# A change to a kernel

A Trainium2 kernel in Tile for eight cores. Each change is traced through the code before it is run; then its result is given, and at the end why.

## The inputs

From the reference program:

~~~python
kernel_name = 'mk_seq_postln_d2_jaxref_r8_027044'
~~~

The reference program's inputs, by name, type and shape, before any split over the cores:

~~~text
L0_attn_hidden_states: bfloat16 [8, 256, 128]
L0_attn_Wq: bfloat16 [256, 128]
L0_attn_Wk: bfloat16 [256, 128]
L0_attn_Wv: bfloat16 [1024, 128]
L0_attn_Wo: bfloat16 [128, 1024]
L0_attn_g_weight: bfloat16 [64]
L0_ffn_gate_w: bfloat16 [2, 128]
L0_ffn_w1: bfloat16 [2, 128, 512]
L0_ffn_b1: bfloat16 [2, 512]
L0_ffn_w2: bfloat16 [2, 512, 128]
L0_ffn_b2: bfloat16 [2, 128]
L0_ffn_sw1: bfloat16 [128, 512]
L0_ffn_sb1: bfloat16 [512]
L0_ffn_sw2: bfloat16 [512, 128]
L0_ffn_sb2: bfloat16 [128]
L1_attn_W_qkv: bfloat16 [128, 384]
L1_attn_W_o: bfloat16 [128, 128]
L1_ffn_Wg: bfloat16 [8, 128]
L1_ffn_W1: bfloat16 [8, 256, 128]
L1_ffn_W2: bfloat16 [8, 256, 128]
L1_ffn_W3: bfloat16 [8, 128, 256]
~~~

## The kernel

This version passes the check below. Lines that stand in the diff are not repeated here, as marked.

~~~python
import numpy as np
from concourse.mybir import DependencyClass, DependencyInfo, DependencyReason
from concourse import mybir
import concourse.bass as bass
F32 = mybir.dt.float32
F16 = mybir.dt.float16
F32R = mybir.dt.float32r
BF16 = mybir.dt.bfloat16
AF = mybir.ActivationFunctionType
# ... lines 10 to 18 stand in the diff
        "L1_ffn_W1": (ALL8, None, None),
        "L1_ffn_W2": (ALL8, None, None),
        "L1_ffn_W3": (ALL8, None, None),
    }
def _consts():
    import ml_dtypes
    bf = ml_dtypes.bfloat16
    p = np.arange(128)[:, None]
    c = np.arange(128)[None, :]
    ident = (p == c)
    ind = np.zeros((128, 256), np.float32)
    ind[:64, 128] = 1.0 / 256
    ind[64:, 129] = 1.0 / 256
    pm = np.zeros((128, 2), np.float32)
    par = (np.arange(128) % 32) // 16
    pm[:, 0] = par == 0
    pm[:, 1] = par == 1
    cum = np.where(c >= p, 1.0, 0.0).astype(bf)
    ca = np.concatenate([ident.astype(bf), pm.view(bf), cum, np.ones((128, 128), bf)], 1)
    m01 = np.where(c >= p, 1.0, 0.0).astype(np.float16)
    ch = np.concatenate([ident.astype(np.float16), m01], 1)
    selb = np.zeros((128, 4, 128), np.float32)
    for g in range(3):
        for cc in range(4):
            selb[32 * g + cc, cc, :] = 1.0
    cb = np.concatenate([ind, np.ones((128, 128), np.float32), selb.reshape(128, -1)], 1).astype(bf)
    gsel = np.zeros((128, 4, 128), np.float16)
    for rg in range(4):
        gsel[rg * 2, rg, :64] = 0.5
        gsel[rg * 2 + 1, rg, 64:] = 0.5
    kmask = np.zeros((128, 4, 128), np.float16)
    for j in range(4):
        kmask[(np.arange(128) % 32) // 8 == j, j, :] = 1.0
    onez = np.zeros((128, 4, 32), np.float16)
    for j in range(4):
        onez[:, j, 8 * j:8 * j + 8] = 1.0
    cg = np.concatenate([gsel.reshape(128, -1), kmask.reshape(128, -1), onez.reshape(128, -1)], 1)
    i = np.arange(128) % 8
    theta = 1.0 / (10000.0 ** ((i % 4) / 4.0))
    ang = np.arange(256)[None, :] * theta[:, None]
    C = np.cos(ang)
    Sn = np.sin(ang) * np.where(i < 4, -1.0, 1.0)[:, None]
    cf = np.concatenate([ident, C, Sn], 1).astype(np.float32)
    return ca, ch, cb, cg, cf
def kernel(tc, ins, outs):
    from contextlib import ExitStack
    nc = tc.nc
    out = outs[0]
    ca, ch, cb, cg, cf = _consts()
    ca_d = nc.inline_tensor(ca, name="cst_a")
    ch_d = nc.inline_tensor(ch, name="cst_h")
    cb_d = nc.inline_tensor(cb, name="cst_b")
    cg_d = nc.inline_tensor(cg, name="cst_g")
    cf_d = nc.inline_tensor(cf, name="cst_f")
# ... lines 73 to 85 stand in the diff
        CA = S([128, 388], BF16, "CA")
# ... lines 87 to 93 stand in the diff
        wv = S([128, 8, 128], BF16, "wv")
        wo = S([128, 1024], BF16, "wo")
        w1n = S([128, 2, 128], BF16, "w1n")
        w2n = S([128, 2, 128], BF16, "w2n")
        w3n = S([128, 256], BF16, "w3n")
        wf1 = S([128, 3, 512], BF16, "wf1")
        wf2 = S([128, 3, 4, 128], BF16, "wf2")
        wqkv = S([128, 384], BF16, "wqkv")
        wo1 = S([128, 128], BF16, "wo1")
        wgn = S([8, 128], BF16, "wgn")
        gb = S([128, 64], BF16, "gb")
        gwb = S([128, 2], BF16, "gwb")
        brow = S([128, 128], BF16, "brow")
        b2r = S([128, 128], BF16, "b2r")
        nc.sync.dma_start(out=xb[:], in_=I["L0_attn_hidden_states"][0].rearrange("(t p) d -> p t d", p=128))
        nc.scalar.dma_start(out=CA[:], in_=ca_d[:, :])
        nc.sync.dma_start(out=wk[:], in_=I["L0_attn_Wk"].rearrange("(c p) d -> p c d", p=128))
        nc.scalar.dma_start(out=wq[:], in_=I["L0_attn_Wq"].rearrange("(c p) d -> p c d", p=128))
        nc.sync.dma_start(out=wv[:, 0:4], in_=I["L0_attn_Wv"].rearrange("(c p) d -> p c d", p=128)[:, 0:4])
        nc.scalar.dma_start(out=wv[:, 4:8], in_=I["L0_attn_Wv"].rearrange("(c p) d -> p c d", p=128)[:, 4:8])
# ... lines 114 to 119 stand in the diff
        nc.sync.dma_start(out=wo[:], in_=I["L0_attn_Wo"][:, :])
        nc.gpsimd.dma_start(out=gwb[:], in_=I["L0_ffn_gate_w"].rearrange("e d -> d e"))
        nc.sync.dma_start(out=w1n[:], in_=I["L1_ffn_W1"][0].rearrange("(p c) d -> p c d", c=2))
        nc.sync.dma_start(out=w2n[:], in_=I["L1_ffn_W2"][0].rearrange("(p c) d -> p c d", c=2))
        nc.sync.dma_start(out=w3n[:], in_=I["L1_ffn_W3"][0])
        for e in range(2):
            nc.gpsimd.dma_start(out=brow[32 * e:32 * e + 4, :], in_=I["L0_ffn_b1"][e].rearrange("(c p) -> c p", c=4))
# ... lines 127 to 133 stand in the diff
        for e in range(2):
            nc.sync.dma_start(out=wf2[:, e], in_=I["L0_ffn_w2"][e].rearrange("(c p) d -> p c d", c=4))
# ... lines 136 to 141 stand in the diff
        m01 = CH[:, 128:256]
        cum = CA[:, 132:260]
        allone = CA[:, 260:388]
        indb = CB[:, 0:256]
        onesb = CB[:, 256:384]
        selb = CB[:, 384:896]
# ... lines 148 to 180 stand in the diff
        pq = PB(0, [128, 2, 256])
        pk = PB(1, [128, 2, 256])
        for c in range(2):
# ... lines 184 to 204 stand in the diff
            for hh in range(2):
# ... lines 206 to 215 stand in the diff
        every = [S([128, 8, 128], BF16, f"every{t}") for t in range(2)]
        wloc = S([128, 768], BF16, "wloc")
        cc = es.enter_context(tc.collective(replica_groups=[list(range(8))],
                                            shared_outs=[wall[:], every[0][:], every[1][:]], sems=3))
# ... lines 220 to 277 stand in the diff
        outt = [S([128, 128], BF16, f"outt{t}") for t in range(2)]
        last_exp = {}
# ... lines 280 to 352 stand in the diff
                p = PB(t, [128, 512])
                mm(p[:], brow[32 * g:32 * g + 32, :], selb[32 * g:32 * g + 32, :], start=True, stop=False,
                   skip_group_check=True)
# ... lines 356 to 511 stand in the diff
            yield
            h2(1)
            h1(3)
            silu(3)
            acc = PB(t, [128, 128])
            mm(acc[:], id32, x32[:], start=True, stop=False)
            w3(0)
            yield
            h2(2)
            w3(1)
            yield
            h2(3)
# ... lines 524 to 533 stand in the diff
        def step(t):
            try:
                labels[t].add(next(gens[t]))
                return True
# ... lines 538 to 544 stand in the diff
        l0_v(1)
        step(1)
        prep_wo()
        step(0)
        step(1)
        step(0)
        step(1)
        prep_experts()
        prep_small()
        step(1)
        prep_wg()
        while "kv" not in labels[0]:
            step(0)
            step(1)
        while "ffn1" not in labels[0] or "ffn1" not in labels[1]:
            if "ffn1" not in labels[0]:
                step(0)
            if "ffn1" not in labels[1]:
                step(1)
        live = [True, True]
        while any(live):
            for t in range(2):
# ... lines 567 to 573 stand in the diff
~~~

## The check

Each version is built for the chip and then run in the instruction-level simulator with its race detector on. The run must end, and the outputs must be finite and agree with the reference within bounds. A version can fail by a data race, a semaphore race, a deadlock, NaN or inf, wrong values, a read of memory that it has not written, or a refusal by the build. The simulator fills memory that was never written with NaN and refuses most reads of bytes that still belong to an earlier tile. Tile gives a tile its slot at its first write; tiles of one tag take their slots in the order in which the code first writes them, while other ready work may be reordered; a deadlock over slots is found when the kernel is built.

## Change 1, to the kernel above

~~~diff
--- before.py
+++ after.py
@@ -10,9 +10,166 @@
 ALU = mybir.AluOpType
 AX = mybir.AxisListType
 EPS = 1e-5
-NWARM = 300
+FILL = 0.7
 SC = float(1.0 / np.sqrt(8.0))
 ALL8 = ("core_a", "core_b", "hbm")
+class Op:
+    __slots__ = ("eng", "dur", "calls", "outs", "ins", "preds", "succs", "prio", "idx", "lat")
+ESZ = {F32: 4, F32R: 4, F16: 2, BF16: 2}
+def _box(ap):
+    ps_, pn = ap.ap[0]
+    sz = ESZ[ap.dtype]
+    p0, f0 = divmod(ap.offset, ps_) if ps_ else (0, ap.offset)
+    ext = sum((n - 1) * st for st, n in ap.ap[1:])
+    return ap.tensor.name, p0, p0 + pn, f0 * sz, (f0 + ext + 1) * sz
+def _psum(ap):
+    return ap.tensor.name.startswith("bank")
+def _n(ap):
+    return int(np.prod([n for _, n in ap.ap[1:]]))
+class Recorder:
+    LAT = {"PE": 200, "ACT": 170, "DVE": 170, "Pool": 170, "SP": 0}
+    def __init__(self, tc, nc):
+        self.tc, self.nc = tc, nc
+        self.ops, self.open = [], None
+        self.avail, self.dummy = {}, None
+    def add(self, eng, dur, call, outs, ins, lat=None):
+        if self.open is not None and eng == "PE":
+            o = self.open
+            if o.calls:
+                o.dur += dur
+                o.calls.append(call)
+                o.outs += outs
+                o.ins += ins
+                return
+        else:
+            o = Op()
+        o.eng, o.dur, o.calls, o.outs, o.ins = eng, dur, [call], list(outs), list(ins)
+        o.lat = self.LAT[eng] if lat is None else lat
+        o.idx = len(self.ops)
+        self.ops.append(o)
+    def group(self):
+        rec = self
+        class Group:
+            def __enter__(self):
+                rec.open = Op()
+                rec.open.calls = []
+            def __exit__(self, *a):
+                rec.open = None
+        return Group()
+    def table(self, name):
+        self.add("ACT", 1283, lambda: self.nc.scalar.preload_act_table_set(name), ["table"], [], 0)
+    def send(self, k, dst, src, cc):
+        def call():
+            inc = cc.remote_dma_broadcast_einops(dst, src, remote_sem=cc.sems[k], repeat="R p f -> S p R f")
+            cc.wait_inc(cc.sems[k], inc, acquire=[dst])
+        self.add("Pool", 1000, call, [dst], [src], 5500 if k == 0 else 1000)
+    def proxy(self, eng):
+        rec = self
+        real = {"PE": self.nc.tensor, "ACT": self.nc.scalar, "DVE": self.nc.vector, "Pool": self.nc.gpsimd,
+                "SP": self.nc.sync}[eng]
+        class Proxy:
+            def __getattr__(self, name):
+                f = getattr(real, name)
+                def call(*a, **kw):
+                    aps = [x for x in [*a, *kw.values()] if hasattr(x, "tensor") and hasattr(x, "ap")]
+                    out, ins = aps[0], aps[1:]
+                    rec.add(eng, rec.cost(eng, name, out, ins), lambda: f(*a, **kw),
+                            [] if eng == "SP" else [out], ins + (["table"] if eng == "ACT" else []))
+                return call
+        return Proxy()
+    def cost(self, eng, name, out, ins):
+        ptr = sum(_n(x) == 1 and x.dtype == F32 for x in ins[1:])
+        if eng == "PE":
+            lhs, rhs = (ins[0], ins[1]) if name == "matmul" else (ins[1], ins[0])
+            n = _n(rhs) if name == "matmul" else 128
+            conc = 4 if lhs.ap[0][1] <= 32 or _n(lhs) <= 32 else 2 if _n(lhs) == 64 else 1
+            return (n * 0.516 + (66 if lhs.dtype == F32R else 0)) / conc
+        if eng == "ACT":
+            return (51 if _psum(ins[0]) else 93) + 0.833 * _n(out) + 93 * ptr
+        if eng == "DVE":
+            if name == "memset":
+                return 60 + 0.5 * _n(out)
+            small = all(ESZ[x.dtype] == 2 for x in [out, *ins] if _n(x) > 1)
+            ps = any(_psum(x) for x in ins)
+            n = _n(ins[0]) if name in ("bn_stats", "max") else _n(out)
+            f = 1.04
+            if small:
+                f = 0.52 if ps or name == "tensor_tensor" else 0.26
+                if name == "scalar_tensor_tensor":
+                    f = 1.04
+            return 65 + f * n + 60 * ptr
+        if eng == "Pool":
+            if _n(out) == 1:
+                return 500 if name == "tensor_tensor" else 175
+            return 95 + (2.0 if name == "tensor_tensor" else 0.9) * _n(out)
+        return 400
+    def link(self):
+        hist = {}
+        for o in self.ops:
+            preds = {}
+            def need(p, data):
+                if p is o:
+                    return
+                if p.eng == o.eng:
+                    w = 0 if o.eng == "PE" or not data else 130
+                else:
+                    w = p.lat if data else 60
+                preds[p] = max(preds.get(p, 0), w)
+            touched = [(k, (ap, 0, 128, 0, 1 << 20) if isinstance(ap, str) else _box(ap))
+                       for k, aps in (("r", o.ins), ("w", o.outs)) for ap in aps]
+            for k, x in touched:
+                bank = x[0].startswith("bank")
+                for p, pk, y in hist.get(x[0], ()):
+                    if k == "r" and pk == "r":
+                        continue
+                    hit = x[1] < y[2] and y[1] < x[2] and x[3] < y[4] and y[3] < x[4]
+                    if hit or (bank and k == "w"):
+                        need(p, pk == "w")
+            for k, x in touched:
+                hist.setdefault(x[0], []).append((o, k, x))
+            o.preds, o.succs = preds, {}
+        for o in self.ops:
+            for p, w in o.preds.items():
+                p.succs[o] = w
+        for o in reversed(self.ops):
+            o.prio = o.dur + max([w + s.prio for s, w in o.succs.items()], default=0)
+    def start0(self, o):
+        return max([self.avail.get(x.tensor.name, 0) for x in o.ins if not isinstance(x, str)] + [0])
+    def schedule(self):
+        self.link()
+        free = {"PE": 800, "ACT": 1600, "DVE": 300, "Pool": 5400, "SP": 7000}
+        ready = {o: self.start0(o) for o in self.ops}
+        left = {o: len(o.preds) for o in self.ops}
+        cand = [o for o in self.ops if not left[o]]
+        order, when = [], {}
+        while cand:
+            est = {o: max(free[o.eng], ready[o]) for o in cand}
+            first = min(cand, key=lambda o: (est[o], -o.prio))
+            lim = est[first] + 60
+            best = max((o for o in cand if o.eng == first.eng and est[o] <= lim), key=lambda o: (o.prio, -o.idx))
+            cand.remove(best)
+            t0 = est[best]
+            order.append((t0, free[best.eng], best))
+            when[best] = t0
+            end = t0 + best.dur
+            free[best.eng] = end
+            for s, w in best.succs.items():
+                ready[s] = max(ready[s], end + w)
+                left[s] -= 1
+                if not left[s]:
+                    cand.append(s)
+        assert len(order) == len(self.ops)
+        self.span = max(free.values())
+        order.sort(key=lambda x: x[0])
+        return order
+    def emit(self):
+        with self.tc.manual_schedule():
+            for t0, was, o in self.schedule():
+                if o.eng == "PE" and t0 - was > 200 and t0 > 1500:
+                    for _ in range(int((t0 - was - 100) * FILL / 66)):
+                        self.dummy()
+                for c in o.calls:
+                    c()
 def input_shard_spec():
     return {
         "L0_attn_hidden_states": (ALL8, None, None),
@@ -73,13 +230,21 @@
     I = {k: v[:] for k, v in ins.items()}
     with ExitStack() as es:
         sb = es.enter_context(tc.sbuf_pool(name="sb", bufs=1))
-        psT = [es.enter_context(tc.psum_pool(name=f"psT{t}", bufs=3 + t)) for t in range(2)]
-        psD = es.enter_context(tc.psum_pool(name="psD", bufs=1))
+        ps = es.enter_context(tc.psum_pool(name="ps", bufs=1))
+        bank = [ps.tile([128, 512], F32, name=f"bank{i}") for i in range(8)]
+        turn = [0, 0]
+        R = Recorder(tc, nc)
+        V, ACT, G, T, SP = R.proxy("DVE"), R.proxy("ACT"), R.proxy("Pool"), R.proxy("PE"), R.proxy("SP")
         def S(shape, dt, name):
             return sb.tile(shape, dt, name=name)
         def PB(t, shape, dt=F32):
-            return psT[t].tile(shape, dt, name=f"pb{t}", tag="pb")
-        mm = nc.tensor.matmul
+            b = bank[turn[0] % 3] if t == 0 else bank[3 + turn[1] % 4]
+            turn[t] += 1
+            n = int(np.prod(shape[1:]))
+            ap = b[:] if dt == F32 else b[:].bitcast(dt)
+            ap = ap[0:shape[0], 0:n]
+            return ap.rearrange("p (a b) -> p a b", a=shape[1]) if len(shape) == 3 else ap
+        mm = T.matmul
         def bc3(ap, k):
             return ap.unsqueeze(1).broadcast_to([ap.shape[0], k, ap.shape[-1]])
         nc.scalar.preload_act_table_set("natural_log_exp_and_others")
@@ -87,7 +252,8 @@
         CH = S([128, 256], F16, "CH")
         CB = S([128, 896], BF16, "CB")
         CG = S([128, 1152], F16, "CG")
-        CF = S([128, 640], F32, "CF")
+        CF = S([128, 512], F32, "CF")
+        CI = S([128, 128], F32, "CI")
         xb = S([128, 2, 128], BF16, "xb")
         wq = S([128, 2, 128], BF16, "wq")
         wk = S([128, 2, 128], BF16, "wk")
@@ -114,6 +280,7 @@
         nc.sync.dma_start(out=CH[:], in_=ch_d[:, :])
         nc.sync.dma_start(out=CB[:], in_=cb_d[:, :])
         nc.sync.dma_start(out=CG[:], in_=cg_d[:, :])
+        nc.sync.dma_start(out=CI[:], in_=cf_d[:, 0:128])
         nc.gpsimd.memset(brow[:], 0.0)
         nc.gpsimd.memset(b2r[:], 0.0)
         nc.gpsimd.dma_start(out=gb[:], in_=I["L0_attn_g_weight"].unsqueeze(0).broadcast_to([128, 64]))
@@ -127,7 +294,7 @@
         nc.gpsimd.dma_start(out=brow[64:68, :], in_=I["L0_ffn_sb1"].rearrange("(c p) -> c p", c=4))
         nc.sync.dma_start(out=wf1[:, 2, :], in_=I["L0_ffn_sw1"][:, :])
         nc.sync.dma_start(out=wf1[:, 0:2, :], in_=I["L0_ffn_w1"].rearrange("e d h -> d e h"))
-        nc.sync.dma_start(out=CF[:], in_=cf_d[:, :])
+        nc.sync.dma_start(out=CF[:], in_=cf_d[:, 128:640])
         nc.gpsimd.dma_start(out=b2r[0:2, :], in_=I["L0_ffn_b2"][:, :])
         nc.gpsimd.dma_start(out=b2r[2:3, :], in_=I["L0_ffn_sb2"].unsqueeze(0))
         nc.sync.dma_start(out=wf2[:, 2], in_=I["L0_ffn_sw2"].rearrange("(c p) d -> p c d", c=4))
@@ -136,6 +303,10 @@
         nc.sync.dma_start(out=wqkv[:], in_=I["L1_attn_W_qkv"][:, :])
         nc.sync.dma_start(out=wo1[:], in_=I["L1_attn_W_o"][:, :])
         nc.sync.dma_start(out=wgn[:], in_=I["L1_ffn_Wg"][:, :])
+        R.avail = {k[:].tensor.name: v for k, v in (
+            (xb, 2800), (CA, 3200), (wk, 3600), (wq, 4050), (wv, 5700), (CH, 5800), (CB, 6600), (CG, 7400), (CI, 7800),
+            (gb, 5000), (wo, 8600), (gwb, 6000), (w1n, 8800), (w2n, 9000), (w3n, 9200), (wf1, 10500), (brow, 7500),
+            (b2r, 8000), (CF, 11400), (wf2, 13600), (wqkv, 13900), (wo1, 14100), (wgn, 14300))}
         idb = CA[:, 0:128]
         pm = CA[:, 128:132].bitcast(F32)
         id16 = CH[:, 0:128]
@@ -148,33 +319,30 @@
         gsel0 = CG[:, 0:512].rearrange("p (j m) -> p j m", j=4)
         kmask = CG[:, 512:1024].rearrange("p (j m) -> p j m", j=4)
         onez = CG[:, 1024:1152].rearrange("p (j m) -> p j m", j=4)
-        id32 = CF[:, 0:128].bitcast(F32R)
-        rC = CF[:, 128:384].rearrange("p (t n) -> p t n", t=2)
-        rS = CF[:, 384:640].rearrange("p (t n) -> p t n", t=2)
+        id32 = CI[:].bitcast(F32R)
+        rC = CF[:, 0:256].rearrange("p (t n) -> p t n", t=2)
+        rS = CF[:, 256:512].rearrange("p (t n) -> p t n", t=2)
         mhalf = S([128, 1], F32, "mhalf")
-        nc.vector.memset(mhalf[:], -0.5)
+        V.memset(mhalf[:], -0.5)
         epsc = S([128, 1], F32, "epsc")
-        nc.vector.memset(epsc[:], EPS)
+        V.memset(epsc[:], EPS)
         vz = S([128, 2, 4, 160], F16, "vz")
-        nc.vector.memset(vz[:], 0.0)
+        V.memset(vz[:], 0.0)
         warm = S([128, 256], BF16, "warm")
-        nc.vector.memset(warm[:], 0.0)
-        wps = psD.tile([128, 512], F32, name="wps")
-        with tc.high_priority(offset=-100000):
-            for _ in range(NWARM):
-                mm(wps[:, 0:128], warm[:, 0:128], warm[:, 128:256], start=True, stop=True)
+        V.memset(warm[:], 0.0)
+        R.dummy = lambda: nc.tensor.matmul(bank[7][:, 0:128], warm[:, 0:128], warm[:, 128:256], start=True, stop=True)
         px = PB(0, [128, 8, 128], BF16)
         for t in range(2):
-            nc.tensor.transpose(px[:, t, :], xb[:, t, :], idb)
+            T.transpose(px[:, t, :], xb[:, t, :], idb)
         pw = PB(1, [128, 8, 128], BF16)
         for c in range(2):
-            nc.tensor.transpose(pw[:, 2 + c, :], wk[:, c, :], idb)
+            T.transpose(pw[:, 2 + c, :], wk[:, c, :], idb)
         for c in range(2):
-            nc.tensor.transpose(pw[:, c, :], wq[:, c, :], idb)
+            T.transpose(pw[:, c, :], wq[:, c, :], idb)
         xT = S([128, 2, 128], BF16, "xT")
-        nc.vector.tensor_copy(xT[:], px[:, 0:2, :])
+        V.tensor_copy(xT[:], px[:, 0:2, :])
         wqkT = S([128, 4, 128], BF16, "wqkT")
-        nc.vector.tensor_copy(wqkT[:], pw[:, 0:4, :])
+        V.tensor_copy(wqkT[:], pw[:, 0:4, :])
         xTf = xT[:].rearrange("p t n -> p (t n)")
         qT = S([128, 2, 256], F16, "qT")
         kEO = S([128, 2, 2, 256], F16, "kEO")
@@ -184,21 +352,21 @@
             mm(pk[:, c, :], wqkT[:, 2 + c, :], xTf, start=True, stop=True)
         for c in range(2):
             mm(pq[:, c, :], wqkT[:, c, :], xTf, start=True, stop=True)
-        nc.scalar.copy(qT[:], pq[:])
-        nc.vector.tensor_scalar(kEO[:, 0], pk[:], pm[:, 0:1], None, ALU.mult)
-        nc.vector.tensor_scalar(kEO[:, 1], pk[:], pm[:, 1:2], None, ALU.mult)
+        ACT.copy(qT[:], pq[:])
+        V.tensor_scalar(kEO[:, 0], pk[:], pm[:, 0:1], None, ALU.mult)
+        V.tensor_scalar(kEO[:, 1], pk[:], pm[:, 1:2], None, ALU.mult)
         pv_ = PB(0, [128, 8, 128], BF16)
         for c in range(8):
-            nc.tensor.transpose(pv_[:, c, :], wv[:, c, :], idb)
+            T.transpose(pv_[:, c, :], wv[:, c, :], idb)
         wvT = S([128, 8, 128], BF16, "wvT")
-        nc.vector.tensor_copy(wvT[:], pv_[:])
+        V.tensor_copy(wvT[:], pv_[:])
         pc = PB(1, [128, 2, 128])
         mm(pc[:, 0, :], xb[:, 0, :], cum, start=True, stop=True)
         mm(pc[:, 1, :], xb[:, 0, :], allone, start=True, stop=False)
         mm(pc[:, 1, :], xb[:, 1, :], cum, start=False, stop=True)
         xc = S([128, 2, 128], F32R, "xc")
         wvTr = S([128, 8, 128], F32R, "wvTr")
-        nc.gpsimd.tensor_copy(wvTr[:], wvT[:])
+        G.tensor_copy(wvTr[:], wvT[:])
         v0 = S([128, 2, 1024], F16, "v0")
         A = {}
         def l0_v(kt):
@@ -206,10 +374,10 @@
                 pp = PB(1, [128, 512])
                 mm(pp[:], xT[:, kt, :], wvT[:].rearrange("p c e -> p (c e)")[:, hh * 512:(hh + 1) * 512],
                    start=True, stop=True)
-                nc.vector.tensor_copy(v0[:, kt, hh * 512:(hh + 1) * 512], pp[:])
+                V.tensor_copy(v0[:, kt, hh * 512:(hh + 1) * 512], pp[:])
         gsel = S([128, 4, 2, 64], F32R, "gsel")
         woT = S([128, 8, 128], F32R, "woT")
-        nc.gpsimd.tensor_tensor(gsel[:].rearrange("p j a e -> p (j a) e"),
+        G.tensor_tensor(gsel[:].rearrange("p j a e -> p (j a) e"),
                                     gsel0.rearrange("p j (a e) -> p (j a) e", a=2),
                                     bc3(gb[:], 8), ALU.mult)
         wall = S([128, 8, 768], BF16, "wall")
@@ -220,58 +388,57 @@
         def prep_wo():
             pw = PB(0, [128, 8, 128], BF16)
             for c in range(8):
-                nc.tensor.transpose(pw[:, c, :], wo[:, c * 128:(c + 1) * 128], idb)
-            nc.scalar.copy(woT[:], pw[:])
+                T.transpose(pw[:, c, :], wo[:, c * 128:(c + 1) * 128], idb)
+            ACT.copy(woT[:], pw[:])
         def prep_experts():
             pw = PB(1, [128, 6, 128], BF16)
             for c in range(2):
-                nc.tensor.transpose(pw[:, c, :], w1n[:, c, :], idb)
-                nc.tensor.transpose(pw[:, 2 + c, :], w2n[:, c, :], idb)
-                nc.tensor.transpose(pw[:, 4 + c, :], w3n[:].rearrange("p (f c) -> p c f", c=2)[:, c, :], idb)
-            nc.vector.tensor_copy(wloc[:], pw[:].rearrange("p c f -> p (c f)"))
-            inc = cc.remote_dma_broadcast_einops(wall[:], wloc[:], remote_sem=cc.sems[0], repeat="R p f -> S p R f")
-            cc.wait_inc(cc.sems[0], inc, acquire=[wall[:]])
+                T.transpose(pw[:, c, :], w1n[:, c, :], idb)
+                T.transpose(pw[:, 2 + c, :], w2n[:, c, :], idb)
+                T.transpose(pw[:, 4 + c, :], w3n[:].rearrange("p (f c) -> p c f", c=2)[:, c, :], idb)
+            V.tensor_copy(wloc[:], pw[:].rearrange("p c f -> p (c f)"))
+            R.send(0, wall[:], wloc[:], cc)
         gwm = S([128, 2], F16, "gwm")
         wsw = S([128, 256], BF16, "wsw")
         wgT = S([128, 8], F32, "wgT")
         def prep_small():
-            nc.gpsimd.tensor_scalar(gwm[:, 0:1], gwb[:, 0:1], -1.0, None, ALU.mult)
-            nc.gpsimd.tensor_copy(gwm[:, 1:2], gwb[:, 1:2])
+            G.tensor_scalar(gwm[:, 0:1], gwb[:, 0:1], -1.0, None, ALU.mult)
+            G.tensor_copy(gwm[:, 1:2], gwb[:, 1:2])
             for a in range(2):
-                nc.gpsimd.tensor_copy(
+                G.tensor_copy(
                     wsw[:].rearrange("p (h a i) -> p a h i", a=2, i=4)[:, a],
                     wqkv[:, 0:256].rearrange("p (h a i) -> p a h i", a=2, i=4)[:, 1 - a])
         wo1r = S([128, 128], F32R, "wo1r")
         def prep_wg():
-            nc.gpsimd.tensor_copy(wo1r[:], wo1[:])
+            G.tensor_copy(wo1r[:], wo1[:])
             pgw = PB(0, [128, 8], BF16)
-            nc.tensor.transpose(pgw[:], wgn[:], idb[0:8, 0:8])
-            nc.vector.tensor_copy(wgT[:], pgw[:])
+            T.transpose(pgw[:], wgn[:], idb[0:8, 0:8])
+            V.tensor_copy(wgT[:], pgw[:])
         w1T = [wall[:, e, 0:512].rearrange("p (w c f) -> p w c f", w=2, c=2) for e in range(8)]
         w3T = [wall[:, e, 512:768].rearrange("p (c f) -> p c f", c=2) for e in range(8)]
         def ln_stats(ps, nm, pool_rsqrt=False):
             st = S([128, 6], F32, f"st{nm}")
             mv = S([128, 2], F32, f"mv{nm}")
             rs = S([128, 1], F32, f"rs{nm}")
-            nc.vector.bn_stats(st[:], ps)
-            nc.vector.bn_aggr(mv[:], st[:])
+            V.bn_stats(st[:], ps)
+            V.bn_aggr(mv[:], st[:])
             if pool_rsqrt:
                 ve = S([128, 1], F32, f"ve{nm}")
-                nc.gpsimd.tensor_scalar(ve[:], mv[:, 1:2], EPS, None, ALU.add)
-                nc.gpsimd.tensor_tensor(rs[:], ve[:], mhalf[:], ALU.pow)
+                G.tensor_scalar(ve[:], mv[:, 1:2], EPS, None, ALU.add)
+                G.tensor_tensor(rs[:], ve[:], mhalf[:], ALU.pow)
             else:
                 ln_ = S([128, 1], F32, f"ln{nm}")
-                nc.scalar.activation(ln_[:], mv[:, 1:2], AF.Ln, bias=epsc[:])
-                nc.scalar.activation(rs[:], ln_[:], AF.Exp, scale=-0.5)
+                ACT.activation(ln_[:], mv[:, 1:2], AF.Ln, bias=epsc[:])
+                ACT.activation(rs[:], ln_[:], AF.Exp, scale=-0.5)
             return mv, rs
         def ln_mid(ps, t, nm):
             mv, rs = ln_stats(ps, nm)
             x32 = S([128, 128], F32R, f"x32_{nm}")
-            nc.vector.tensor_scalar(x32[:], ps, mv[:, 0:1], rs[:], ALU.subtract, ALU.mult)
+            V.tensor_scalar(x32[:], ps, mv[:, 0:1], rs[:], ALU.subtract, ALU.mult)
             pt = PB(t, [128, 128])
             mm(pt[:], x32[:], id32, start=True, stop=True)
             xTt = S([128, 128], F16, f"xT_{nm}")
-            nc.scalar.copy(xTt[:], pt[:])
+            ACT.copy(xTt[:], pt[:])
             return x32, xTt
         qkr, k4s = {}, {}
         Y = {}
@@ -280,73 +447,69 @@
         table = []
         def silu_table():
             if not table:
-                table.append(nc.scalar.preload_act_table_set("silu_and_others"))
-                order_after(table[0], *last_exp.values())
-        def order_after(ins, *firsts):
-            for e in firsts:
-                tc.add_manual_dep(ins.ins, e.ins.name, DependencyInfo(DependencyClass.NoSync, DependencyReason.SCHED_ONLY))
-        last_silu = []
-        def after_exp(ins):
-            silu_table()
-            order_after(ins, table[0])
-            last_silu.append(ins)
-        def after_exp_old(ins):
-            for e in last_exp.values():
-                tc.add_manual_dep(ins.ins, e.ins.name, DependencyInfo(DependencyClass.NoSync, DependencyReason.SCHED_ONLY))
+                table.append(1)
+                R.table("silu_and_others")
         def prog(t):
             for kb in range(t, -1, -1):
                 for rgs in ((0, 1), (2, 3)) if t == 0 else ((0, 1, 2, 3),):
                     ps = {rg: PB(t, [128, 4, 128]) for rg in rgs}
-                    for s in (0, 2, 1, 3):
-                        c, par = s // 2, s % 2
-                        for rg in rgs:
-                            r = slice(32 * rg, 32 * rg + 32)
-                            mm(ps[rg][:, s, :], kEO[r, par, c, kb * 128:(kb + 1) * 128],
-                               qT[r, c, t * 128:(t + 1) * 128], start=True, stop=True)
+                    with R.group():
+                        for s in (0, 2, 1, 3):
+                            c, par = s // 2, s % 2
+                            for rg in rgs:
+                                r = slice(32 * rg, 32 * rg + 32)
+                                mm(ps[rg][:, s, :], kEO[r, par, c, kb * 128:(kb + 1) * 128],
+                                   qT[r, c, t * 128:(t + 1) * 128], start=True, stop=True)
                     for rg in rgs:
                         a = S([128, 4, 128], F16, f"A{t}{kb}{rg}")
-                        nc.scalar.activation(a[:], ps[rg][:], AF.Square, bias=1.0, scale=0.25)
+                        ACT.activation(a[:], ps[rg][:], AF.Square, bias=1.0, scale=0.25)
                         if kb == t:
-                            nc.vector.tensor_tensor(a[:], a[:], bc3(m01, 4), ALU.mult)
+                            V.tensor_tensor(a[:], a[:], bc3(m01, 4), ALU.mult)
                         A[t, kb, rg] = a
                 yield
             yn = S([128, 8, 128], F32R, f"yn{t}")
             def yt_(c):
                 yt = PB(t, [128, 4, 128])
-                for rg in range(4):
-                    mm(yt[:, rg, :], wvTr[:, c * 4 + rg, :], xc[:, t, :], start=(rg == 0), stop=False,
-                       skip_group_check=True)
+                with R.group():
+                    for rg in range(4):
+                        mm(yt[:, rg, :], wvTr[:, c * 4 + rg, :], xc[:, t, :], start=(rg == 0), stop=False,
+                           skip_group_check=True)
                 return yt
             yts = [yt_(c) for c in range(2)] if t == 1 else []
             for c in range(2):
                 yt = yts[c] if t == 1 else yt_(c)
-                for rg in range(4):
-                    for kt in range(t, -1, -1):
-                        for par in range(2):
-                            h = c * 8 + rg * 2 + par
-                            mm(yt[64 * par:64 * par + 64, rg, :], v0[:, kt, h * 64:(h + 1) * 64],
-                               A[t, kt, rg][:, c * 2 + par, :],
-                               start=False, stop=(kt == 0), skip_group_check=True)
+                with R.group():
+                    for rg in range(4):
+                        for kt in range(t, -1, -1):
+                            for par in range(2):
+                                h = c * 8 + rg * 2 + par
+                                mm(yt[64 * par:64 * par + 64, rg, :], v0[:, kt, h * 64:(h + 1) * 64],
+                                   A[t, kt, rg][:, c * 2 + par, :],
+                                   start=False, stop=(kt == 0), skip_group_check=True)
                 y2 = S([128, 4, 128], BF16, f"y2{t}{c}")
-                nc.scalar.activation(y2[:], yt[:], AF.Square)
+                ACT.activation(y2[:], yt[:], AF.Square)
                 pm_ = PB(t, [128, 128])
-                for rg in range(4):
-                    mm(pm_[:], indb[:, 128 - 2 * rg:256 - 2 * rg], y2[:, rg, :], start=(rg == 0), stop=(rg == 3))
+                with R.group():
+                    for rg in range(4):
+                        mm(pm_[:], indb[:, 128 - 2 * rg:256 - 2 * rg], y2[:, rg, :], start=(rg == 0), stop=(rg == 3))
                 rms = S([128, 128], F32R, f"rms{t}{c}")
                 lnm = S([128, 128], F32, f"lnm{t}{c}")
-                nc.scalar.activation(lnm[:], pm_[:], AF.Ln, bias=epsc[:])
-                nc.scalar.activation(rms[:], lnm[:], AF.Exp, scale=-0.5)
+                ACT.activation(lnm[:], pm_[:], AF.Ln, bias=epsc[:])
+                ACT.activation(rms[:], lnm[:], AF.Exp, scale=-0.5)
                 pbc = PB(t, [128, 4, 128])
-                for rg in range(4):
-                    mm(pbc[:, rg, :], gsel[:, rg].rearrange("p a e -> p (a e)"), rms[:], start=True, stop=True)
+                with R.group():
+                    for rg in range(4):
+                        mm(pbc[:, rg, :], gsel[:, rg].rearrange("p a e -> p (a e)"), rms[:], start=True, stop=True)
                 ys = S([128, 4, 128], F32, f"ys{t}{c}")
-                nc.scalar.copy(ys[:], yt[:])
-                nc.vector.tensor_tensor(yn[:, c * 4:(c + 1) * 4, :], ys[:], pbc[:], ALU.mult)
+                ACT.copy(ys[:], yt[:])
+                V.tensor_tensor(yn[:, c * 4:(c + 1) * 4, :], ys[:], pbc[:], ALU.mult)
                 yield
             po = PB(t, [128, 128])
             mm(po[:], idb, xb[:, t, :], start=True, stop=False)
-            for k in range(8):
-                mm(po[:], yn[:, k, :], woT[:, k, :], start=False, stop=(k == 7))
+            for c in range(2):
+                with R.group():
+                    for k in range(4 * c, 4 * c + 4):
+                        mm(po[:], yn[:, k, :], woT[:, k, :], start=False, stop=(k == 7))
             x32, xTt = ln_mid(po[:], t, f"0{t}")
             yield
             def ph_(g):
@@ -356,156 +519,168 @@
                 return p
             phs = {2: ph_(2)}
             pg = PB(t, [128, 128])
-            for e in range(2):
-                mm(pg[:], gwm[:, e:e + 1].broadcast_to([128, 128]), xTt[:], start=(e == 0), stop=(e == 1))
+            with R.group():
+                for e in range(2):
+                    mm(pg[:], gwm[:, e:e + 1].broadcast_to([128, 128]), xTt[:], start=(e == 0), stop=(e == 1))
             phs[0] = ph_(0)
             phs[1] = ph_(1)
             xm = S([128, 2, 128], F16, f"xm{t}")
-            nc.vector.scalar_tensor_tensor(xm[:, 0, :], pg[:], 0.0, xTt[:], ALU.is_le, ALU.mult)
-            nc.vector.scalar_tensor_tensor(xm[:, 1, :], pg[:], 0.0, xTt[:], ALU.is_gt, ALU.mult)
+            V.scalar_tensor_tensor(xm[:, 0, :], pg[:], 0.0, xTt[:], ALU.is_le, ALU.mult)
+            V.scalar_tensor_tensor(xm[:, 1, :], pg[:], 0.0, xTt[:], ALU.is_gt, ALU.mult)
             hbs = {}
             for g in (2, 0, 1):
                 rhs = xTt[:] if g == 2 else xm[:, g, :]
-                for c in range(4):
-                    mm(phs[g][:, c * 128:(c + 1) * 128], wf1[:, g, c * 128:(c + 1) * 128], rhs, start=False,
-                       stop=(c == 3), skip_group_check=True)
+                with R.group():
+                    for c in range(4):
+                        mm(phs[g][:, c * 128:(c + 1) * 128], wf1[:, g, c * 128:(c + 1) * 128], rhs, start=False,
+                           stop=(c == 3), skip_group_check=True)
                 hb = S([128, 4, 128], F16, f"hb{t}{g}")
                 if g == 0:
-                    nc.vector.tensor_scalar(hb[:].rearrange("p c n -> p (c n)"), phs[g][:], 0.0, None, ALU.max)
+                    V.tensor_scalar(hb[:].rearrange("p c n -> p (c n)"), phs[g][:], 0.0, None, ALU.max)
                 else:
-                    nc.scalar.activation(hb[:].rearrange("p c n -> p (c n)"), phs[g][:], AF.Relu)
+                    ACT.activation(hb[:].rearrange("p c n -> p (c n)"), phs[g][:], AF.Relu)
                 hbs[g] = hb
             po = PB(t, [128, 128])
             mm(po[:], onesb, b2r[:], start=True, stop=False)
             mm(po[:], id32, x32[:], start=False, stop=False)
             for g in (2, 0, 1):
-                for c in range(4):
-                    mm(po[:], hbs[g][:, c, :], wf2[:, g, c, :], start=False, stop=(g == 1 and c == 3))
+                with R.group():
+                    for c in range(4):
+                        mm(po[:], hbs[g][:, c, :], wf2[:, g, c, :], start=False, stop=(g == 1 and c == 3))
             yield
             x32, xTt = ln_mid(po[:], t, f"1{t}")
             Y[t] = x32
             yield
             pp = PB(t, [128, 4, 128])
-            mm(pp[:, 0, :], wqkv[:, 0:128], xTt[:], start=True, stop=True)
-            mm(pp[:, 1, :], wqkv[:, 128:256], xTt[:], start=True, stop=True)
-            mm(pp[:, 2, :], wsw[:, 0:128], xTt[:], start=True, stop=True)
-            mm(pp[:, 3, :], wsw[:, 128:256], xTt[:], start=True, stop=True)
+            with R.group():
+                mm(pp[:, 0, :], wqkv[:, 0:128], xTt[:], start=True, stop=True)
+                mm(pp[:, 1, :], wqkv[:, 128:256], xTt[:], start=True, stop=True)
+                mm(pp[:, 2, :], wsw[:, 0:128], xTt[:], start=True, stop=True)
+                mm(pp[:, 3, :], wsw[:, 128:256], xTt[:], start=True, stop=True)
             r1 = S([128, 2, 128], F32, f"r1{t}")
             r2 = S([128, 2, 128], F32, f"r2{t}")
             qk = S([128, 2, 128], F16, f"qk{t}")
-            nc.vector.tensor_tensor(r1[:], pp[:, 0:2, :], bc3(rC[:, t, :], 2), ALU.mult)
-            nc.vector.tensor_tensor(r2[:], pp[:, 2:4, :], bc3(rS[:, t, :], 2), ALU.mult)
-            nc.vector.tensor_tensor(qk[:], r1[:], r2[:], ALU.add)
+            V.tensor_tensor(r1[:], pp[:, 0:2, :], bc3(rC[:, t, :], 2), ALU.mult)
+            V.tensor_tensor(r2[:], pp[:, 2:4, :], bc3(rS[:, t, :], 2), ALU.mult)
+            V.tensor_tensor(qk[:], r1[:], r2[:], ALU.add)
             k4 = S([128, 4, 128], F16, f"k4{t}")
-            nc.vector.tensor_tensor(k4[:], kmask, bc3(qk[:, 1, :], 4), ALU.mult)
+            V.tensor_tensor(k4[:], kmask, bc3(qk[:, 1, :], 4), ALU.mult)
             qkr[t], k4s[t] = qk, k4
             pvv = PB(t, [128, 128])
             mm(pvv[:], xTt[:], wqkv[:, 256:384], start=True, stop=True)
-            nc.scalar.copy(vz[:, t].rearrange("p r (j w) -> p r j w", w=40)[:, :, :, 0:8],
+            ACT.copy(vz[:, t].rearrange("p r (j w) -> p r j w", w=40)[:, :, :, 0:8],
                            pvv[:].rearrange("p (r j i) -> p r j i", r=4, j=4))
             yield "kv"
             P = {}
             for kb in range(t, -1, -1):
                 for rgs in ((0, 1), (2, 3)) if t == 0 else ((0, 1, 2, 3),):
                     ps = {rg: PB(t, [128, 4, 128]) for rg in rgs}
-                    for j in range(4):
-                        for rg in rgs:
-                            r = slice(32 * rg, 32 * rg + 32)
-                            mm(ps[rg][:, j, :], k4s[kb][r, j, :], qk[r, 0, :], start=True, stop=True)
+                    with R.group():
+                        for j in range(4):
+                            for rg in rgs:
+                                r = slice(32 * rg, 32 * rg + 32)
+                                mm(ps[rg][:, j, :], k4s[kb][r, j, :], qk[r, 0, :], start=True, stop=True)
                     for rg in rgs:
                         p_ = S([128, 4, 128], F16, f"P{t}{kb}{rg}")
-                        nc.scalar.activation(p_[:], ps[rg][:], AF.Exp, scale=SC)
+                        ACT.activation(p_[:], ps[rg][:], AF.Exp, scale=SC)
                         if kb == t:
-                            nc.vector.tensor_tensor(p_[:], p_[:], bc3(m01, 4), ALU.mult)
+                            V.tensor_tensor(p_[:], p_[:], bc3(m01, 4), ALU.mult)
                         P[kb, rg] = p_
                 yield
             pO = PB(t, [128, 128])
             pD = PB(t, [128, 128])
             for kb in range(t, -1, -1):
-                for j in range(4):
-                    for rg in range(4):
-                        o = slice(32 * rg, 32 * rg + 32)
-                        mm(pD[o, :], onez[:, j, :], P[kb, rg][:, j, :], start=(kb == t and j == 0),
-                           stop=(kb == 0 and j == 3), skip_group_check=True)
-                    for rg in range(4):
-                        o = slice(32 * rg, 32 * rg + 32)
-                        mm(pO[o, :], vz[:, kb, rg, 32 * j:32 * j + 32], P[kb, rg][:, j, :],
-                           start=(kb == t and j == 0), stop=(kb == 0 and j == 3), skip_group_check=True)
+                with R.group():
+                    for j in range(4):
+                        for rg in range(4):
+                            o = slice(32 * rg, 32 * rg + 32)
+                            mm(pD[o, :], onez[:, j, :], P[kb, rg][:, j, :], start=(kb == t and j == 0),
+                               stop=(kb == 0 and j == 3), skip_group_check=True)
+                        for rg in range(4):
+                            o = slice(32 * rg, 32 * rg + 32)
+                            mm(pO[o, :], vz[:, kb, rg, 32 * j:32 * j + 32], P[kb, rg][:, j, :],
+                               start=(kb == t and j == 0), stop=(kb == 0 and j == 3), skip_group_check=True)
             lD = S([128, 128], F32, f"lD{t}")
             rD = S([128, 128], F32, f"rD{t}")
-            nc.scalar.activation(lD[:], pD[:], AF.Ln)
-            last_exp[t] = nc.scalar.activation(rD[:], lD[:], AF.Exp, scale=-1.0)
+            ACT.activation(lD[:], pD[:], AF.Ln)
+            ACT.activation(rD[:], lD[:], AF.Exp, scale=-1.0)
             oT = S([128, 128], F32R, f"oT{t}")
-            nc.vector.tensor_tensor(oT[:], pO[:], rD[:], ALU.mult)
+            V.tensor_tensor(oT[:], pO[:], rD[:], ALU.mult)
             pf = PB(t, [128, 128])
             mm(pf[:], id32, Y[t][:], start=True, stop=False)
             mm(pf[:], oT[:], wo1r[:], start=False, stop=True)
             yield
             mv, rs = ln_stats(pf[:], f"2{t}", pool_rsqrt=(t == 1))
             x32 = S([128, 128], F32R, f"x32_2{t}")
-            nc.vector.tensor_scalar(x32[:], pf[:], mv[:, 0:1], rs[:], ALU.subtract, ALU.mult)
+            V.tensor_scalar(x32[:], pf[:], mv[:, 0:1], rs[:], ALU.subtract, ALU.mult)
             pt = PB(t, [128, 128])
             mm(pt[:], x32[:], id32, start=True, stop=True)
             xT16 = S([128, 128], F16, f"xT16{t}")
             xT32 = S([128, 128], F32, f"xT32{t}")
-            nc.vector.tensor_copy(xT32[:], pt[:])
-            nc.vector.tensor_copy(xT16[:], pt[:])
+            V.tensor_copy(xT32[:], pt[:])
+            V.tensor_copy(xT16[:], pt[:])
             yield "ffn1"
             pg = PB(t, [128, 8])
             mm(pg[:], xT32[:], wgT[:], start=True, stop=True)
             p1 = {}
             def h1(q):
                 p1[q] = PB(t, [128, 4, 128])
-                for k in range(4):
-                    e, c = 2 * q + k // 2, k % 2
-                    mm(p1[q][:, k, :], w1sel(0, e, c), xT16[:], start=True, stop=True)
+                with R.group():
+                    for k in range(4):
+                        e, c = 2 * q + k // 2, k % 2
+                        mm(p1[q][:, k, :], w1sel(0, e, c), xT16[:], start=True, stop=True)
             def w1sel(w, e, c):
                 return wall[:, e, (w * 2 + c) * 128:(w * 2 + c + 1) * 128]
             s1 = {}
             def silu(q):
                 s1[q] = S([128, 4, 128], F16, f"s1{t}{q}")
-                after_exp(nc.scalar.activation(s1[q][:], p1[q][:], AF.Silu))
+                silu_table()
+                ACT.activation(s1[q][:], p1[q][:], AF.Silu)
             h1(0)
             sc = S([128, 8], F32, f"sc{t}")
-            nc.vector.tensor_copy(sc[:], pg[:])
+            V.tensor_copy(sc[:], pg[:])
             mx = S([128, 8], F32, f"mx{t}")
-            nc.vector.max(mx[:], sc[:])
+            V.max(mx[:], sc[:])
             nb = S([128, 1], F32, f"nb{t}")
-            nc.vector.tensor_scalar(nb[:], mx[:, 0:1], mx[:, 1:2], -0.5, ALU.add, ALU.mult)
+            V.tensor_scalar(nb[:], mx[:, 0:1], mx[:, 1:2], -0.5, ALU.add, ALU.mult)
             th = S([128, 8], F32, f"th{t}")
-            after_exp(nc.scalar.activation(th[:], sc[:], AF.Tanh, bias=nb[:]))
+            silu_table()
+            ACT.activation(th[:], sc[:], AF.Tanh, bias=nb[:])
             silu(0)
             mk = S([128, 8], F32, f"mk{t}")
-            nc.vector.tensor_scalar(mk[:], sc[:], mx[:, 1:2], 0.5, ALU.is_ge, ALU.mult)
+            V.tensor_scalar(mk[:], sc[:], mx[:, 1:2], 0.5, ALU.is_ge, ALU.mult)
             gt = S([128, 8], F16, f"gt{t}")
-            nc.vector.scalar_tensor_tensor(gt[:], th[:], 1.0, mk[:], ALU.add, ALU.mult)
+            V.scalar_tensor_tensor(gt[:], th[:], 1.0, mk[:], ALU.add, ALU.mult)
             h1(1)
             silu(1)
             xg = S([128, 8, 128], F16, f"xg{t}")
             for hf in range(2):
                 pgb = PB(t, [128, 4, 128])
-                for k in range(4):
-                    e = hf * 4 + k
-                    mm(pgb[:, k, :], gt[:, e:e + 1].broadcast_to([128, 128]), id16, start=True, stop=True)
+                with R.group():
+                    for k in range(4):
+                        e = hf * 4 + k
+                        mm(pgb[:, k, :], gt[:, e:e + 1].broadcast_to([128, 128]), id16, start=True, stop=True)
                 gsrc = pgb
                 if hf == 1:
                     gsrc = S([128, 4, 128], F16, f"g16{t}{hf}")
-                    nc.scalar.copy(gsrc[:], pgb[:])
-                nc.vector.tensor_tensor(xg[:, hf * 4:hf * 4 + 4, :], gsrc[:], bc3(xT16[:], 4), ALU.mult)
+                    ACT.copy(gsrc[:], pgb[:])
+                V.tensor_tensor(xg[:, hf * 4:hf * 4 + 4, :], gsrc[:], bc3(xT16[:], 4), ALU.mult)
             yield
             hd, p2 = {}, {}
             def h2(q):
                 p2[q] = PB(t, [128, 4, 128])
-                for k in range(4):
-                    e, c = 2 * q + k // 2, k % 2
-                    mm(p2[q][:, k, :], w1sel(1, e, c), xg[:, e, :], start=True, stop=True)
+                with R.group():
+                    for k in range(4):
+                        e, c = 2 * q + k // 2, k % 2
+                        mm(p2[q][:, k, :], w1sel(1, e, c), xg[:, e, :], start=True, stop=True)
                 hd[q] = S([128, 4, 128], BF16, f"hd{t}{q}")
-                nc.vector.tensor_tensor(hd[q][:], p2[q][:], s1[q][:], ALU.mult)
+                V.tensor_tensor(hd[q][:], p2[q][:], s1[q][:], ALU.mult)
             def w3(q):
-                for k in range(4):
-                    e, c = 2 * q + k // 2, k % 2
-                    mm(acc[:], hd[q][:, k, :], wall[:, e, 512 + c * 128:512 + c * 128 + 128], start=False,
-                       stop=(q == 3 and k == 3))
+                with R.group():
+                    for k in range(4):
+                        e, c = 2 * q + k // 2, k % 2
+                        mm(acc[:], hd[q][:, k, :], wall[:, e, 512 + c * 128:512 + c * 128 + 128], start=False,
+                           stop=(q == 3 and k == 3))
             h2(0)
             h1(2)
             silu(2)
@@ -524,10 +699,9 @@
             w3(2)
             w3(3)
             if t == 1:
-                back = nc.scalar.preload_act_table_set("natural_log_exp_and_others")
-                order_after(back, *last_silu)
+                R.table("natural_log_exp_and_others")
             mv, rs = ln_stats(acc[:], f"3{t}", pool_rsqrt=(t == 0))
-            nc.vector.tensor_scalar(outt[t][:], acc[:], mv[:, 0:1], rs[:], ALU.subtract, ALU.mult)
+            V.tensor_scalar(outt[t][:], acc[:], mv[:, 0:1], rs[:], ALU.subtract, ALU.mult)
             yield "done"
         gens = [prog(0), prog(1)]
         labels = [set(), set()]
@@ -538,7 +712,7 @@
             except StopIteration:
                 return False
         step(0)
-        nc.vector.tensor_copy(xc[:], pc[:])
+        V.tensor_copy(xc[:], pc[:])
         l0_v(0)
         step(1)
         step(0)
@@ -567,7 +741,6 @@
                 if live[t]:
                     live[t] = step(t)
         for t in range(2):
-            inc = cc.remote_dma_broadcast_einops(every[t][:], outt[t][:], remote_sem=cc.sems[1 + t],
-                                                 repeat="R p f -> S p R f")
-            cc.wait_inc(cc.sems[1 + t], inc, acquire=[every[t][:]])
-            nc.sync.dma_start(out=out.rearrange("b (t p) d -> p t b d", p=128)[:, t], in_=every[t][:])
+            R.send(1 + t, every[t][:], outt[t][:], cc)
+            SP.dma_start(out=out.rearrange("b (t p) d -> p t b d", p=128)[:, t], in_=every[t][:])
+        R.emit()
~~~

### Trace

1. The diff, hunk by hunk.
 - Header: `NWARM` goes. `FILL`, `Op`, `_box` and `Recorder` arrive: calls are recorded, linked by byte ranges, list-scheduled, then emitted under `manual_schedule`.
 - Pools: `psT[0]` (3 slots), `psT[1]` (4) and `psD` become eight fixed tiles `bank0..bank7`. `PB` rotates over banks 0-2 for t=0 and 3-6 for t=1.
 - Constants: `CF` splits into `CI` (128 columns) and `CF` (512). `id32`, `rC` and `rS` move. `R.avail` holds arrival estimates.
 - Prologue: calls go through proxies. The 300 warm matmuls become `R.dummy` into bank 7.
 - `prog`: matmul runs are wrapped in `R.group()`. The order edges become a `"table"` pseudo-operand.
 - Sends: `R.send` and `SP.dma_start`, then `R.emit()`.

2. Constants. `CI` loads `cf_d[:, 0:128]` (ident) and `CF` loads `cf_d[:, 128:640]`, so `rC` at 0:256 is C and `rS` at 256:512 is Sn. Each range has its own load. This closes.

3. Does `add` lose a grouped matmul? On the first call in a group `o.calls` is empty, so control falls through, fills the open `Op` and appends it. Later calls extend it and return. No `yield` lies inside a group. The lambda closes over the locals of its own `call`, so arguments do not drift. This closes.

4. Can the scheduler move a consumer before its producer? `link` compares each operand with the whole history of its tensor. An overlap of partitions and bytes gives an edge, and a PSUM write also gets an edge from any earlier access of that bank. An accumulation therefore keeps recorded order. Candidates enter only when `left` is 0, so emission respects those edges. The consequence is that recorded order alone decides which logical tile owns a bank.

5. Could a dummy read `warm` unwritten? The dummy is not recorded, so no link edge ties it to the memset. DVE is free at 300. The two one-column memsets cost about 60 each and `vz` (1280 elements) costs 700, so `warm`, which has no recorded successor, starts near 1120. The first transposes need `CA`, available at 3200, and dummies need `t0 > 1500`. The memset sorts ahead. Bank 7 has no other user. This closes.

6. The rotation. Formerly a new tile took a free slot, and its first write could be held until a slot was released. Now `turn[t]` advances on each `PB` call, whether or not the earlier view is finished. Question: is any view still needed when its bank comes round again?

 Prologue, t=0: `px`, `pq`, `pv_` take banks 0, 1, 2. The score tiles of `step(0)` take 0, 1, 2, 0, and every earlier reader is already recorded. For t=1: `pw`, `pk`, `pc` take 3, 4, 5. The first `step(0)` takes no t=1 bank, so `xc` copies `pc` safely, and `l0_v(0)` takes 6 and 3. This part closes.

7. Retention stage, t=1. After `l0_v(0)` `turn[1]` is 5. The kb=1 scores use turns 5-8, `l0_v(1)` uses 9 and 10, and the kb=0 scores use 11-14. Then `yts = [yt_(c) for c in range(2)] if t == 1 else []` takes turn 15 (bank 6) for yts[0] and turn 16 (bank 3) for yts[1].
 - c=0: `pm_` turn 17, bank 4; `pbc` turn 18, bank 5.
 - Between the two steps only `step(0)` runs, which takes no t=1 bank. `prep_experts` comes later.
 - c=1: `pm_` turn 19, bank 6, free by then; `pbc` turn 20, bank 3.

 Bank 3 still holds yts[1]. The recorded order is `mm(pbc[:, rg, :], ...)` and only afterwards `ACT.copy(ys[:], yt[:])`. The `pbc` group has a write edge from the earlier square of `yt`, and the copy has a read edge from the `pbc` group. So `ys` receives the gate-times-rms broadcast instead of the attention sums, and `yn` for heads 8-15 of token tile 1 becomes `pbc` times `pbc`. The access is ordered, so this is not a race: it is a wrong operand on every schedule.

8. The same stage for t=0: `yt`, `pm_`, `pbc` occupy three consecutive turns and `yt` is read before the next lap. `prep_wo` and `prep_wg` fall between steps, not inside a live range. This closes.

9. FFN stage, t=0, three banks. The calls are `phs = {2: ph_(2)}`, `pg = PB(...)`, `phs[0] = ph_(0)`, `phs[1] = ph_(1)`. Call the banks a, b, c; the fourth turn is a again. `ph_(1)` writes its bias with `start=True` to bank a, over the bias held for g=2, before any `phs[2]` matmul is recorded.

 Then in `for g in (2, 0, 1)`, g=2 accumulates `wf1[:, 2]` products onto the bias of expert 1, and its Relu reads that. For g=1 the matmuls use `start=False` on the same bank. The Trainium skill's PSUM page states that a matmul without `first_mm` adds where the written bit is set, and the g=2 matmuls set it. So the g=1 hidden layer contains the whole g=2 pre-activation as well. `skip_group_check=True` on these calls disables the group check. With four banks, t=1 fits a, b, c, d exactly.

 In the former version `phs[1]` could wait for the release of `pg`, whose readers do not depend on `phs[1]`. That wait has no counterpart now.

10. Remaining live ranges.
 - Layer 1 attention: `pO`, `pD`, `pf` are three turns, and `pD` and `pO` are read before the next one.
 - Final stage: `acc` is followed by `h2(2)` and `h2(3)`, which take the other two banks for t=0. `acc` survives.
 - Router: `pg`, then `h1(0)`, then the copy to `sc` before `h1(1)`. Safe.

11. Table order. `R.table` writes `"table"` and every activation reads it, so Silu and Tanh stay after the load, and all Ln and Exp recorded earlier stay before it. This closes.

12. Sends. `call` pairs `cc.sems[k]` with its own `inc`, with k = 0, 1, 2 used once each. The source is linked to its writer, and the output DMA reads `every[t]` after the send. Nothing is shared between waits. The printed lines do not show how `manual_schedule` works internally.

13. Does the damage stay finite and visible? Steps 7 and 9 mix finite, written PSUM data: bias, products, and a gate times rms. No memory is unwritten, and fixed tiles have no slot wait that could deadlock. Eight tiles of 2 KiB per partition fill 16 KiB of PSUM exactly. Step 9 corrupts the shared expert and expert 1 for all tokens of tile 0, and step 7 corrupts half the heads of tile 1. Later layer norms rescale but do not restore these terms.

14. Weighing. Both faults hold on every schedule, because the recorder orders the clobber itself. Step 7 hits token tile 1 in the attention layer, and step 9 hits tile 0 in the FFN. A refusal over the overlapping accumulation is a lesser possibility, since the bias and FFN matmuls skip that check. The forecast is a run that ends with finite outputs that disagree with the reference.

Verdict before the run: it gives wrong values (chance of passing: 4 in 100).

### Result

The version failed with a data race.

~~~text
concourse.bass_interp.WorkerRaceCondition: Worker process crashed during simulation: 1 (exit code 1), 2 (exit code 1), 3 (exit code 1), 4 (exit code 1), 5 (exit code 1), 6 (exit code 1), 7 (exit code 1), 8 (exit code 1)
Worker 1 raised bass_rust.PsumBankConflict: PSUM bank conflict (core 0): PE WRITE(bank2_102) and the earlier PE WRITE(bank2_102) both use PSUM bank 2, partitions 0-31, and nothing orders them: the earlier instruction is PE instruction #512 and engine PE is only synchronized with PE instructions through #492. PSUM collision: two Tensor Engine matmuls from different row tiles (stationary operands at SBUF partitions 64 and 32, tiling mode 32x128) write the same PSUM bank quadrant (partitions 0-127 and 0-127) without ordering. The PE array runs different row tiles of one tiling mode concurrently;  [cut]
Prior Instruction I-690 :  PE Matmult wait:S[DVE_88]>=33 out=[dt.float32@bank2_102_set:[[512, 128], [1, 512]]] in=[dt.bfloat16@CB_111_set+57728:[[896, 32], [1, 512]], dt.bfloat16@brow_130_set+8192:[[128, 32], [1, 128]]] start_tensor_calc=True stop_tensor_calc=False tile_size=(32, 128) tile_position=(64, 0) ldweights=False  update:S[PE_88]++1 layer=timed_kernel
Current Instruction I-693 :  PE Matmult out=[dt.float32@bank2_102_set:[[512, 128], [1, 512]]] in=[dt.bfloat16@CB_111_set+29056:[[896, 32], [1, 512]], dt.bfloat16@brow_130_set+4096:[[128, 32], [1, 128]]] start_tensor_calc=True stop_tensor_calc=False tile_size=(32, 128) tile_position=(32, 0) ldweights=False  layer=timed_kernel
Prior Instruction Traceback:
File "kernel.py", line 746, in kernel
R.emit()
File "kernel.py", line 172, in emit
c()
File "kernel.py", line 76, in <lambda>
rec.add(eng, rec.cost(eng, name, out, ins), lambda: f(*a, **kw),
Current Instruction Tr
~~~

## Trying a fix

Step 9 found this: the prior instruction, from SBUF partition 64, is the bias of `ph_(2)`, turn 17; the current one, from 32, is `ph_(1)`, turn 20; both select `bank2`. The repair records `ph_(1)` after the Relu of g=2. Step 7's `yt` copy moves ahead of `pbc`.

~~~diff
--- before.py
+++ after.py
@@ -497,10 +497,10 @@
                 ACT.activation(lnm[:], pm_[:], AF.Ln, bias=epsc[:])
                 ACT.activation(rms[:], lnm[:], AF.Exp, scale=-0.5)
+                ys = S([128, 4, 128], F32, f"ys{t}{c}")
+                ACT.copy(ys[:], yt[:])
                 pbc = PB(t, [128, 4, 128])
                 with R.group():
                     for rg in range(4):
                         mm(pbc[:, rg, :], gsel[:, rg].rearrange("p a e -> p (a e)"), rms[:], start=True, stop=True)
-                ys = S([128, 4, 128], F32, f"ys{t}{c}")
-                ACT.copy(ys[:], yt[:])
                 V.tensor_tensor(yn[:, c * 4:(c + 1) * 4, :], ys[:], pbc[:], ALU.mult)
                 yield
@@ -524,5 +524,4 @@
                     mm(pg[:], gwm[:, e:e + 1].broadcast_to([128, 128]), xTt[:], start=(e == 0), stop=(e == 1))
             phs[0] = ph_(0)
-            phs[1] = ph_(1)
             xm = S([128, 2, 128], F16, f"xm{t}")
             V.scalar_tensor_tensor(xm[:, 0, :], pg[:], 0.0, xTt[:], ALU.is_le, ALU.mult)
@@ -541,4 +540,6 @@
                     ACT.activation(hb[:].rearrange("p c n -> p (c n)"), phs[g][:], AF.Relu)
                 hbs[g] = hb
+                if g == 2:
+                    phs[1] = ph_(1)
             po = PB(t, [128, 128])
             mm(po[:], onesb, b2r[:], start=True, stop=False)
~~~

The Relu waits for the g=2 matmuls and the new bias waits for the Relu, so the two row tiles are ordered. The copy saves turn 16 before turn 20 writes bank 3. No turn number changes, and the other live ranges, recounted to the last turns of both programs, fit three and four banks. No memory is added. The remaining risk is a later fault in the sends or the fixed order, which the first failure may have hidden. Chance of passing: 77 in 100.

The patched version passed the check.

The pass confirms that the simulator accepts the pair of bias writes in their new places; the patched version was not run on a chip. It cures the fault: for t=0 the g=1 bias now follows the g=2 Relu, which also keeps the g=2 bias. It gives up preloading that bias. The moved `ACT.copy` was not tested alone, and `PB` still has no check for a live view.

## Why change 1 failed

The deciding rule stands in the message and on the Trainium skill's PSUM page: different row tiles of one tiling mode must not write one bank and quadrant at the same time, and software must order them. An edge from `link` between two PE calls fixes emission order and creates no wait.

Before the change each bias had its own pool tile, and for t=0 `phs[1]` had to wait for a released slot.

A chip would be harmed by the lost bias. The lost bias gives wrong numbers regardless of timing.

The trace in hindsight. Step 9 reached the exact pair but treated it only as lost data. Step 4, "emission respects those edges", was taken as sufficient order between two matmuls, and step 14 then ranked wrong values first. None of these steps compared the row tiles, although `brow[32 * g:32 * g + 32, :]` shows 32-row operands whose start depends on g.

Step 9's data analysis stands by the code, though the failing run reached no output. Step 7's second fault also stands on recount. The patched version does not have it, because `ACT.copy(ys[:], yt[:])` is recorded before `pbc`; no run tested that hunk alone.

To carry over. When pool tiles are replaced by a hand rotation over fixed PSUM banks, list every pair of matmuls of one tiling mode that write one bank and quadrant with no wait between them, such as the wait for a reader, and compare their stationary start partitions: queue order does not protect different row tiles of one tiling mode.
